# A change to a kernel

A Trainium2 kernel in raw Bass. Each change is traced through the code before it is run; then its result is given, and at the end why.

## The inputs

From the reference program:

~~~python
kernel_name = 'mk_seq_postln_d1_jaxref_r8_d150b4'
~~~

The reference program's inputs, by name, type and shape:

~~~text
L0_attn_x: float32 [16, 512, 128]
L0_attn_gamma: float32 [128]
L0_attn_w_q: float32 [128, 128]
L0_attn_w_kv: float32 [128, 256]
L0_attn_w_out: float32 [128, 128]
L0_ffn_w1_w: float32 [512, 128]
L0_ffn_w1_s: float32 [512]
L0_ffn_w2_w: float32 [512, 128]
L0_ffn_w2_s: float32 [512]
L0_ffn_h1_w: float32 [512, 512]
L0_ffn_h1_s: float32 [512]
L0_ffn_h2_w: float32 [512, 512]
L0_ffn_h2_s: float32 [512]
L0_ffn_w3_w: float32 [128, 512]
L0_ffn_w3_s: float32 [128]
~~~

## The kernel

This version passes the check below. Parts that the changes do not touch are left out, as marked.

~~~python
from contextlib import ExitStack
import concourse.bass as bass
from concourse import mybir
F32 = mybir.dt.float32
F32R = mybir.dt.float32r
ALU = mybir.AluOpType
ACT = mybir.ActivationFunctionType
AX = mybir.AxisListType
P = 128
H, DH = 8, 16
MAIN, PROD8, ONE, LIN = 128, 128, 136, 137
FEAT, DUP, HEAD = 153, 153, 160
SIG, DEN = 16, 17
VS = DH + 1
KV = P + H * VS
REST = FEAT - MAIN
LN_EPS, DEN_EPS, NORM_EPS = 1e-5, 1e-5, 1e-12
FRONT, MIDDLE, FFN, TAIL = range(4)
RING = (
    ("stateT", MIDDLE, 0), ("restT", MIDDLE, 1), ("xT", FRONT, 2), ("acc0", MIDDLE, 0), ("acc1", MIDDLE, 1),
    ("kv0", FRONT, 3), ("kv1", FRONT, 2), ("kv2", FRONT, 3), ("kv3", FRONT, 2), ("qT", FRONT, 0), ("out", MIDDLE, 1),
    ("sq0", FRONT, 2), ("sq1", FRONT, 1), ("rest0", FRONT, 3), ("sq2", FRONT, 0), ("sq3", FRONT, 2), ("sq4", FRONT, 1),
    ("rest1", FRONT, 3), ("sq5", FRONT, 0), ("sq6", FRONT, 2), ("state", FRONT, 1), ("sq7", FRONT, 3))
FPS = (
    ("a0", FFN, 0), ("b0", FFN, 1), ("a1", FFN, 2), ("b1", FFN, 3), ("a2", FFN, 0), ("b2", FFN, 1), ("a3", FFN, 2),
    ("b3", FFN, 3), ("yT", TAIL, 0), ("two0", FFN, 1), ("two1", FFN, 2), ("two2", FFN, 3), ("two3", FFN, 0),
    ("three0", FFN, 1), ("three1", FFN, 3), ("three2", FFN, 2), ("x1T", MIDDLE, 0), ("three3", FFN, 1), ("y", FFN, 3))
FIRST_ONLY = {"xT": 2}
ELSEWHERE = {(1, "kv2"), (1, "kv3"), (1, "qT")}
def is_positive(count):
    return not isinstance(count, int) or count > 0
def bank_of(table, what):
    return next(b for w, _, b in table if w == what)
def writes_before(table, batches, t, what, bank=None):
    if not isinstance(t, int):
        full = max([stage for _, stage, _ in table] + [FIRST_ONLY.get(w, 0) for w, _, _ in table])
        per_step = sum(bank in (None, b) and w not in FIRST_ONLY for w, _, b in table)
        return per_step * (t - full) + writes_before(table, batches, full, what, bank)
    at = [w for w, _, _ in table].index(what)
    return sum(bank in (None, b) and (step < t or n < at) and 0 <= step - stage < FIRST_ONLY.get(w, batches)
               and (step, w) not in ELSEWHERE
               for step in range(t + 1) for n, (w, stage, b) in enumerate(table))
def build(nc, x, xT, w_q, w_kv, w_out, w1t, w2t, h1t, h2t, w3t, scales, consts, sel_d, rn_rows, out):
    B, N, D = x.shape
    HID = w1t.shape[1]
    NT = N // P
    KT = HID // P
    assert D == P and H * DH == P and NT == 4 and KT == 4 and B % 2 == 0
    x_d = x.rearrange("b (p j) d -> b p j d", j=NT)
    x_res_d = x.rearrange("b (j p) d -> b p j d", j=NT)
# ... lines 51 to 53 left out
    with ExitStack() as ctx:
        def sb(name, shape, dt=F32):
            return ctx.enter_context(nc.sbuf_tensor(name, shape, dt))
        def sem(name):
            return ctx.enter_context(nc.semaphore(name))
        ring = ctx.enter_context(nc.psum_tensor("ring", [P, 4, 512], F32))
        fps = ctx.enter_context(nc.psum_tensor("fps", [P, 4, 512], F32))
        w_qkv_raw = sb("w_qkv_raw", [P, 3 * P])
        w_qkv = sb("w_qkv", [P, KV + P])
        w_qkv_hi = sb("w_qkv_hi", [P, KV + P], F32R)
        w_qkv_lo = sb("w_qkv_lo", [P, KV + P], F32R)
# ... lines 65 to 71 left out
        sel_raw = sb("sel_raw", [P, 5 * P])
        sel = sb("sel", [P, 5 * P], F32R)
# ... lines 74 to 80 left out
        WN = oh2 + KT * HID
        LOADS = (2, 1, 1, 1)
        w_parts = ((0, o3), (o3, oh1), (oh1, oh2), (oh2, WN))
        to_act = oh1 + 5 * N // 2
        CHECKS = ((0, o3, 0), (o3, oh1, 1), (oh1, to_act, 2), (to_act, oh2, 2), (oh2, WN, 3))
        w_hi = sb("w_hi", [P, WN], F32R)
        w_raw = sb("w_raw", [P, WN])
        x_nrm = sb("x_nrm", [P, NT, D])
# ... lines 89 to 92 left out
        rn = sb("rn", [P, NT])
        rn_row = sb("rn_row", [P, N])
        x_cols = sb("x_cols", [P, N])
        x_scaled = sb("x_scaled", [P, N])
        xn = sb("xn", [P, NT, D])
        xnT_hi = sb("xnT_hi", [P, N], F32R)
        xnT_lo = sb("xnT_lo", [P, N], F32R)
        v_one = sb("v_one", [P, NT, H, 2 * DH])
        phi_k = sb("phi_k", [P, NT, H, HEAD])
        k_half = sb("k_half", [P, 2, H])
        k_mid = sb("k_mid", [P, 2, H, DH])
        qT = [sb(f"qT{g}", [P, N], F32R) for g in range(2)]
# ... lines 105 to 122 left out
        x1T = [sb(f"x1T_{n}", [P, N], F32R) for n in ("hi", "lo")]
# ... lines 124 to 135 left out
        consts_loaded, scales_loaded, sel_loaded = sem("consts_loaded"), sem("scales_loaded"), sem("sel_loaded")
        sel_ready = sem("sel_ready")
        qkv_w_loaded, w_out_loaded = sem("qkv_w_loaded"), sem("w_out_loaded")
        ffn_w_loaded = [sem(f"ffn_w_loaded{n}") for n in range(4)]
        nrm_loaded, x1_nrm_loaded, res_loaded = sem("nrm_loaded"), sem("x1_nrm_loaded"), sem("res_loaded")
        cols_loaded, rn_stored, rn_row_loaded = sem("cols_loaded"), sem("rn_stored"), sem("rn_row_loaded")
        x_scaled_ready, x_lo_ready = sem("x_scaled_ready"), sem("x_lo_ready")
        stored = sem("stored")
        consts_set = sem("consts_set")
        qkv_w_ready = sem("qkv_w_ready")
        w_hi_ready = [sem(f"w_hi_ready{part}") for part in range(4)]
        front_full, front_free, q_front_ready = sem("front_full"), sem("front_free"), sem("q_front_ready")
        first_lo_ready, lo_sums_ready, lo_sums_added, lo_sum_ready = (
            sem(n) for n in ("first_lo_ready", "lo_sums_ready", "lo_sums_added", "lo_sum_ready"))
        sq_ready, ss_ready, ssc_ready, rn_ready, xn_ready = (
            sem(n) for n in ("sq_ready", "ss_ready", "ssc_ready", "rn_ready", "xn_ready"))
        x_hi_ready, q_hi_ready, q_lo_ready = sem("x_hi_ready"), sem("q_hi_ready"), sem("q_lo_ready")
        ring_full = sem("ring_full")
        ring_free = [sem(f"ring_free{b}") for b in range(4)]
        phi_k_ready, k_half_ready, k_mid_ready, k_small_ready = (
            sem(n) for n in ("phi_k_ready", "k_half_ready", "k_mid_ready", "k_small_ready"))
# ... lines 157 to 174 left out
        HALVES = (slice(0, N // 2), slice(N // 2, N))
        THREE_BANK, Y_BANK, YT_BANK = (1, 0), (3, 2), (1, 0)
        def peeled(step, t):
            step(t, t % 2, *(0 <= t - stage < B for stage in range(4)))
        def steps_from_2(eng, step):
            peeled(step, 2)
            with eng.Fori(0, B // 2 - 2) as r:
                for half in range(2):
                    step(2 * r + 3 + half, (1 + half) % 2, True, True, True, True)
            for t in range(B - 1, B + 3):
                peeled(step, t)
        def written(table, t, what):
            return writes_before(table, B, t, what) + 1
        def read(table, t, what):
            return writes_before(table, B, t, what, bank_of(table, what)) + 1
        def is_step(t, n):
            return isinstance(t, int) and t == n
        def x_tiles(t, tile):
            return tile[:, :] if t == 1 else tile[:, :].rearrange("c (p j) -> c j p", j=NT)
        def ring_tiles(t):
            bank = ring[:, bank_of(RING, "xT"), :]
            return bank if t == 1 else bank.rearrange("c (j p) -> c j p", j=NT)
        FRONT_BANK = {"kv2": 1, "kv3": 2, "qT": 3}
        def front_bank(t, what):
            return fps[:, FRONT_BANK[what], :] if is_step(t, 1) and what in FRONT_BANK else ring[:, bank_of(RING, what), :]
        def wait_kv(eng, t, j):
            if is_step(t, 1) and j >= 2:
                eng.wait_ge(front_free, j - 1)
            else:
                eng.wait_ge(ring_free[bank_of(RING, f"kv{j}")], read(RING, t, f"kv{j}"))
        W_CHUNKS = [(b - a) // N for a, b in w_parts]
        def weight_chunks(eng, part, chunks):
            eng.wait_ge(ffn_w_loaded[part], 16 * LOADS[part])
            for n in chunks:
                c = w_parts[part][0] + n * N
                yield w_hi[:, c:c + N], w_raw[:, c:c + N]
        def low_bits(a, b):
            return w_raw[:, a:b].bitcast(mybir.dt.uint16).rearrange("p (n two) -> p n two", two=2)[:, :, 0]
        def products(eng, j):
            base = phi_k[:, j, :, LIN:LIN + DH]
            part, (hs, hn), (es, en) = base.ap[0], base.ap[1], base.ap[2]
            fixed = bass.AP(base.tensor, base.offset, [part, [hs, hn], [0, 7], [es, en]])
            moved = bass.AP(base.tensor, base.offset + es, [part, [hs, hn], [1, 7], [es, en]])
            out = phi_k[:, j, :, DH:MAIN].rearrange("p h (s e) -> p h s e", e=DH)
            return eng.tensor_tensor(out, fixed, moved, ALU.mult)
        @block.sync
        def _(sp):
            sp.dma_start(x_nrm[:, :, :], x_d[0]).then_inc(nrm_loaded, 16)
            sp.dma_start(w_qkv_raw[:, 0:2 * P], w_kv).then_inc(qkv_w_loaded, 16)
            sp.dma_start(w_qkv_raw[:, 2 * P:], w_q).then_inc(qkv_w_loaded, 16)
            def load_ffn_weights(part, *weights):
                for o, w in weights:
                    k, n = w.shape[0] // P, w.shape[1]
                    sp.dma_start(w_raw[:, o:o + k * n].rearrange("p (k n) -> p k n", k=k),
                                 w.rearrange("(k p) n -> p k n", p=P)).then_inc(ffn_w_loaded[part], 16)
            def load_norm_parts(n):
                sp.wait_ge(sq_ready, n)
                sp.dma_start(x_nrm[:, :, :], x_d[bass.ds(n, 1)].rearrange("b p j d -> (b p) j d"))\
                    .then_inc(nrm_loaded, 16)
            def load_cols(n):
                if is_positive(n - 2):
                    sp.wait_ge(x_scaled_ready, n - 2)
                sp.dma_start(x_cols[:, :], xT[bass.ds(n, 1)].rearrange("b d n -> (b d) n")).then_inc(cols_loaded, 16)
            def spread_norms(n):
                sp.wait_ge(rn_ready, n + 1)
                sp.dma_start(rn_d, rn[:, :]).then_inc(rn_stored, 16)
                sp.wait_ge(rn_stored, 16 * (n - 1))
                sp.dma_start(rn_row[:, :], rn_all).then_inc(rn_row_loaded, 16)
            def load_residual(n):
                if is_positive(n):
                    sp.wait_ge(ring_free[bank_of(RING, "out")], read(RING, n, "out"))
                sp.dma_start(x_res[:, :, :], x_res_d[bass.ds(n, 1)].rearrange("b p j d -> (b p) j d"))\
                    .then_inc(res_loaded, 16)
            def step(t, par, front, middle, ffn, tail):
                if front and not is_step(t, B - 1):
                    if not is_step(t, 1):
                        load_norm_parts(t + 1)
                    load_cols(t + 1)
                    if not is_step(t, 1):
                        spread_norms(t + 1)
                if front:
                    load_residual(t)
                if is_step(t, 1):
                    spread_norms(2)
                if is_step(t, B + 2):
                    for half in range(2):
                        js = slice(2 * half, 2 * half + 2)
                        sp.wait_ge(z_scaled, half + 1)
                        sp.dma_start(out_d[B - 1][:, js, :], o_b[:, js, :]).then_inc(stored, 16)
                elif tail:
                    sp.wait_ge(out_ready, t - 2)
                    sp.dma_start(out_d[bass.ds(t - 3, 1)].rearrange("b p j d -> (b p) j d"), o_b[:, :, :])\
                        .then_inc(stored, 16)
            load_ffn_weights(0, (o1, w1t), (o2, w2t))
            load_ffn_weights(1, (o3, w3t))
            sp.dma_start(sel_raw[:, :], sel_d).then_inc(sel_loaded, 16)
            sp.dma_start(o_b[:, :, :], x_res_d[1]).then_inc(x1_nrm_loaded, 16)
            load_ffn_weights(2, (oh1, h1t))
            load_ffn_weights(3, (oh2, h2t))
            load_residual(0)
            sp.dma_start(w_o[:, :], w_out).then_inc(w_out_loaded, 16)
            sp.wait_ge(xn_ready, 1)
            sp.dma_start(x_nrm[:, :, :], x_d[2]).then_inc(nrm_loaded, 16)
            peeled(step, 1)
            steps_from_2(sp, step)
            sp.wait_ge(stored, 16 * (B + 1))
        @block.tensor
        def _(pe):
            def bank_wait(table, free, t, what):
                before = read(table, t, what) - 1
                if is_positive(before):
                    pe.wait_ge(free[bank_of(table, what)], before)
            def transpose_x(t):
                pe.wait_ge(xn_ready, t + 1)
                bank_wait(RING, ring_free, t, "xT")
                for j in range(NT):
                    mm = nc.tensor.transpose(ring[:, bank_of(RING, "xT"), j * P:(j + 1) * P], xn[:, j, :], ident)
                mm.then_inc(ring_full, 1)
                if is_step(t, 0):
                    keep_busy(256)
                    keep_busy(256)
            def project_kv(t, j):
                if j == 0 and not is_step(t, 0) and not is_step(t, 1):
                    pe.wait_ge(x_lo_ready, t - 1)
                elif j == 0:
                    pe.wait_ge(ring_free[bank_of(RING, "xT")], read(RING, t, "xT"))
                    if is_step(t, 0):
                        pe.wait_ge(qkv_w_ready, 7)
                if not (is_step(t, 1) and j >= 2):
                    bank_wait(RING, ring_free, t, f"kv{j}")
                for n, (x_part, w_part) in enumerate(((xnT_hi, w_qkv_hi), (xnT_hi, w_qkv_lo), (xnT_lo, w_qkv_hi))):
                    mm = nc.tensor.matmul(front_bank(t, f"kv{j}")[:, 0:KV], x_part[:, j * P:(j + 1) * P],
                                          w_part[:, 0:KV], start=(n == 0), stop=(n == 2))
                mm.then_inc(front_full if is_step(t, 1) and j >= 2 else ring_full, 1)
            def project_q(t):
                if not is_step(t, 1):
                    bank_wait(RING, ring_free, t, "qT")
                for n, (x_part, w_part) in enumerate(((xnT_hi, w_qkv_hi), (xnT_hi, w_qkv_lo), (xnT_lo, w_qkv_hi))):
                    mm = nc.tensor.matmul(front_bank(t, "qT"), w_part[:, KV:], x_part[:, :],
                                          start=(n == 0), stop=(n == 2))
                mm.then_inc(front_full if is_step(t, 1) else ring_full, 1)
            def wait_q_lo(t, g):
                if g == 0:
                    pe.wait_ge(q_lo_ready, t + 1)
                elif is_step(t, 1):
                    pe.wait_ge(q_front_ready, 1)
                else:
                    pe.wait_ge(ring_free[bank_of(RING, "qT")], read(RING, t, "qT"))
            def sums_of_q(t, f):
                g, l = f // 4, f % 4
                if f == 0 and is_step(t, 0):
                    pe.wait_ge(sel_ready, 1)
                if l == 0:
                    wait_q_lo(t, g)
                bank_wait(RING, ring_free, t, f"sq{f}")
                nc.tensor.matmul(ring[:, bank_of(RING, f"sq{f}"), :], sel[:, l * P:(l + 1) * P], qT[g][:, :],
                                 start=True, stop=True).then_inc(ring_full, 1)
                if is_step(t, 0) and 2 <= f < 7 or is_step(t, 1) and 2 <= f < 5:
                    keep_busy(P)
            def rest_of_q(t, g):
                wait_q_lo(t, g)
                bank_wait(RING, ring_free, t, f"rest{g}")
                nc.tensor.matmul(ring[:, bank_of(RING, f"rest{g}"), :], sel[:, 4 * P:5 * P], qT[g][:, :],
                                 start=True, stop=True).then_inc(ring_full, 1)
            def state(t, tiles=range(NT)):
                bank = bank_of(RING, "state")
                for j in tiles:
                    if j == 0:
                        bank_wait(RING, ring_free, t, "state")
                    pe.wait_ge(phi_k_ready, NT * t + j + 1)
                    pe.wait_ge(k_small_ready, 2 * t + j // 2 + 1)
# ... lines 346 to 351 left out
                if NT - 1 in tiles:
                    mm.then_inc(ring_full, 1)
            def transpose_state(t):
                pe.wait_ge(ring_free[bank_of(RING, "state")], read(RING, t - 1, "state"))
                bank_wait(RING, ring_free, t, "stateT")
                for g in range(2):
                    mm = nc.tensor.transpose(ring[:, bank_of(RING, "stateT"), g * P:(g + 1) * P],
                                             st[:, g, 0:MAIN], ident)
                mm.then_inc(ring_full, 1)
            def transpose_rest(t):
                pe.wait_ge(st_rest_ready, t)
                bank_wait(RING, ring_free, t, "restT")
                nc.tensor.transpose(ring[:, bank_of(RING, "restT"), 0:P],
                                    st_rest[:, :, :, :].rearrange("p g j f -> p (g j f)"), ident).then_inc(ring_full, 1)
            def apply_main(t):
                pe.wait_ge(ring_free[bank_of(RING, "stateT")], read(RING, t, "stateT"))
                for g in range(2):
                    bank_wait(RING, ring_free, t, f"acc{g}")
                for g in range(2):
                    for hh in range(4):
                        f = 4 * (hh // 2) + 2 * g + hh % 2
                        if (g, hh) == (1, 3):
                            pe.wait_ge(ring_free[bank_of(RING, "restT")], read(RING, t, "restT"))
                        nc.tensor.matmul(ring[32 * hh:32 * hh + 32, bank_of(RING, f"acc{g}"), :],
                                         w_main[:, g * P + 32 * hh:g * P + 32 * hh + 32], phiT[:, f, :],
# ... lines 377 to 385 left out
            def project_out(t):
                pe.wait_ge(att_ready, t)
                bank_wait(RING, ring_free, t, "out")
                for j in range(NT):
                    mm = nc.tensor.matmul(ring[:, bank_of(RING, "out"), j * P:(j + 1) * P],
                                          att[:, j * P:(j + 1) * P], w_o[:, :], start=True, stop=True)
                mm.then_inc(ring_full, 1)
            def transpose_x1(t, par):
                pe.wait_ge(x1_ready, t)
                bank_wait(FPS, f_free, t, "x1T")
                for j in range(NT):
                    mm = nc.tensor.transpose(fps[:, bank_of(FPS, "x1T"), j * P:(j + 1) * P], x1[par][:, j, :], ident)
                mm.then_inc(f_full, 1)
# ... lines 399 to 407 left out
            def layer1(t, m, in_full):
                for what, o in ((f"a{m}", o1), (f"b{m}", o2)):
                    bank_wait(FPS, f_free, t, what)
                    if what == "a0":
                        pe.wait_ge(f_free[bank_of(FPS, "x1T")], read(FPS, t - 1, "x1T"))
                    product(bank_of(FPS, what), o + m * P, x1T[0][:, :], x1T[1][:, :], True, True, in_full)\
                        .then_inc(f_full, 1)
# ... lines 415 to 429 left out
            def layer2(t, m, tiles, in_full):
                hidden(t, f"two{m}", oh1, HID, 0, None, m, tiles, in_full)
            def layer3(t, m, tiles, in_full):
                hidden(t, f"three{m}", oh2, HID, 1, "two", m, tiles, in_full)
            def layer4(t, tiles, in_full):
                hidden(t, "y", o3, D, 0, "three", 0, tiles, in_full)
            def transpose_y(t):
                pe.wait_ge(f_free[bank_of(FPS, "y")], read(FPS, t - 1, "y"))
                bank_wait(FPS, f_free, t, "yT")
                for j in range(NT):
                    mm = nc.tensor.transpose(fps[:, bank_of(FPS, "yT"), j * P:(j + 1) * P], yT[:, j * P:(j + 1) * P],
                                             ident)
                mm.then_inc(f_full, 1)
# ... lines 443 to 463 left out
            def last_transposes():
                for half in range(2):
                    pe.wait_ge(y_copied, half + 1)
                    for j in (2 * half, 2 * half + 1):
                        mm = nc.tensor.transpose(fps[:, YT_BANK[half], j * P:(j + 1) * P], yT[:, j * P:(j + 1) * P],
                                                 ident)
                    mm.then_inc(yT_full, 1)
            def steps_with(in_full):
                def step(t, par, front, middle, ffn, tail):
                    if is_step(t, 2):
# ... lines 474 to 481 left out
                        state(1, (0,))
                        pe.wait_ge(front_free, 2)
                        transpose_x1(1, 0)
                        sums_of_q(1, 5)
# ... lines 486 to 519 left out
                        project_kv(t, 2)
                        project_kv(t, 3)
                    if ffn:
                        layer2(t, 1, (0, 1, 2), in_full)
                        layer2(t, 0, (3,), in_full)
                        layer2(t, 1, (3,), in_full)
                    if front:
                        project_q(t)
                    if is_step(t, 0):
                        keep_busy(N)
                    if ffn:
                        layer2(t, 2, (0, 1, 2), in_full)
                    if middle:
                        project_out(t)
                    if ffn:
                        layer2(t, 2, (3,), in_full)
                        layer2(t, 3, (0, 1, 2, 3), in_full)
                    if front:
                        sums_of_q(t, 0)
# ... lines 539 to 587 left out
            def keep_busy(columns, bank=0, ones=v_one[:, :, :, :].rearrange("p j h e -> p (j h e)")):
                nc.tensor.matmul(fps[:, bank, 0:columns], ones[:, 0:P], ones[:, 0:columns], start=True, stop=True)
# ... lines 590 to 616 left out
        def _(act):
            def square(t):
                if is_step(t, 1):
                    act.wait_ge(x1_nrm_loaded, 16)
                elif is_step(t, 0):
                    act.wait_ge(nrm_loaded, 16)
                else:
                    act.wait_ge(nrm_loaded, 16 * t)
                if is_positive(t):
                    act.wait_ge(ss_ready, t)
                nc.scalar.activation(sq[:, :, :], o_b if is_step(t, 1) else x_nrm[:, :, :], ACT.Square)\
                    .then_inc(sq_ready, 1)
            def ring_copy(t, what, out, in_, scale=1.0, last=True):
                act.wait_ge(ring_full, written(RING, t, what))
                op = nc.scalar.activation(out, in_, ACT.Copy, scale=scale)
                if last:
                    op.then_inc(ring_free[bank_of(RING, what)], 1)
            def x_hi(t):
                act.wait_ge(ring_full, written(RING, t, "xT"))
                nc.scalar.activation(x_tiles(t, xnT_hi), ring_tiles(t), ACT.Copy).then_inc(x_hi_ready, 1)
            def copy_kv(t, j):
                bank = front_bank(t, f"kv{j}")
                k = bank[:, 0:P].rearrange("p (h e) -> p h e", e=DH)
                v = bank[:, P:KV].rearrange("p (h e) -> p h e", e=VS)
                if is_step(t, 1) and j >= 2:
                    act.wait_ge(front_full, j - 1)
                else:
                    act.wait_ge(ring_full, written(RING, t, f"kv{j}"))
                nc.scalar.activation(phi_k[:, j, :, LIN:LIN + DH], k, ACT.Copy)
                nc.scalar.activation(phi_k[:, j, :, DUP:HEAD], k[:, :, 0:HEAD - DUP], ACT.Copy)
                nc.scalar.activation(v_one[:, j, :, 0:VS], v, ACT.Copy)\
                    .then_inc(front_free if is_step(t, 1) and j >= 2 else ring_free[bank_of(RING, f"kv{j}")], 1)
            def copy_q(t):
                if is_step(t, 1):
                    act.wait_ge(front_full, 3)
                else:
                    act.wait_ge(ring_full, written(RING, t, "qT"))
                bank = front_bank(t, "qT")
                nc.scalar.activation(qT[0][0:64, :], bank[0:64, :], ACT.Copy).then_inc(q_hi_ready, 1)
                nc.scalar.activation(qT[1][64:P, :], bank[64:P, :], ACT.Copy).then_inc(q_hi_ready, 1)
            def square_sums(t, *tiles):
                for f in tiles:
                    act.wait_ge(ring_full, written(RING, t, f"sq{f}"))
                    bank = bank_of(RING, f"sq{f}")
                    nc.scalar.activation(phiT[:, f, :], ring[:, bank, :], ACT.Square).then_inc(ring_free[bank], 1)
            def square_rest(t, g):
                bank = bank_of(RING, f"rest{g}")
                act.wait_ge(ring_full, written(RING, t, f"rest{g}"))
                nc.scalar.activation(restq[g][:, :], ring[:, bank, :], ACT.Square, bias=shift_c)\
                    .then_inc(ring_free[bank], 1)
            def x1_hi(t):
                act.wait_ge(f_full, written(FPS, t, "x1T"))
                nc.scalar.activation(x1T[0][:, :], fps[:, bank_of(FPS, "x1T"), :], ACT.Copy).then_inc(x1hi_ready, 1)
            def weights_low_bits(n):
                a, b, part = CHECKS[n]
                for loaded in range(1, part + 1):
                    act.wait_ge(ffn_w_loaded[loaded], 16 * LOADS[loaded])
                if n > 1:
                    act.wait_ge(lo_sums_ready, n - 1)
                unused = hid[1][1][:, :, :].rearrange("p k n -> p (k n)")
                nc.scalar.activation(unused[:, 0:b - a], low_bits(a, b), ACT.Copy, accum_out=lo_sums[:, n:n + 1])\
                    .then_inc(lo_sums_ready, 1)
            def round_weights(part, chunks):
                for rounded, raw in weight_chunks(act, part, chunks):
                    nc.scalar.activation(rounded, raw, ACT.Copy).then_inc(w_hi_ready[part], 1)
            def state_copy(t):
                ring_copy(t, "state", st[:, :, :].rearrange("p g f -> p (g f)"),
                          ring[:, bank_of(RING, "state"), 0:2 * FEAT])
            def load_table(function, source=half_c):
                nc.scalar.activation(table_use[:, :], source, function)
            def silu(t, m):
                act.wait_ge(f_full, written(FPS, t, f"a{m}"))
                if m >= 2:
                    act.wait_ge(f_free[bank_of(FPS, f"b{m - 2}")], read(FPS, t, f"b{m - 2}"))
                nc.scalar.activation(gate[:, m % 2, :], fps[:, bank_of(FPS, f"a{m}"), :], ACT.Silu,
                                     scale=s1_c[:, m:m + 1]).then_inc(f_free[bank_of(FPS, f"a{m}")], 1)
            def gate_hi(t, m):
                act.wait_ge(f_free[bank_of(FPS, f"b{m}")], read(FPS, t, f"b{m}"))
                nc.scalar.activation(hid[0][0][:, m, :], h32[:, m, :], ACT.Copy).then_inc(hi_ready, 1)
# ... lines 696 to 704 left out
            def last_gelu(t):
                for half, cols in enumerate(HALVES):
                    act.wait_ge(half_full, half + 1)
                    bank = fps[:, THREE_BANK[half], 0:N // 2]
                    nc.scalar.activation(hid[0][0][:, 3, cols], bank, ACT.Gelu, scale=hs2_c[:, 3:4])\
                        .then_inc(half_hi_ready, 1)
                    nc.scalar.activation(bank, bank, ACT.Gelu, scale=hs2_c[:, 3:4]).then_inc(half_gelu_ready, 1)
            def last_copy():
                for half, cols in enumerate(HALVES):
                    act.wait_ge(y_full, half + 1)
                    nc.scalar.activation(yT[:, cols], fps[:, Y_BANK[half], 0:N // 2], ACT.Copy, scale=s3_c)\
                        .then_inc(y_copied, 1)
            def copy_y(t):
                act.wait_ge(f_full, written(FPS, t, "y"))
                nc.scalar.activation(yT[:, :], fps[:, bank_of(FPS, "y"), :], ACT.Copy, scale=s3_c)\
                    .then_inc(f_free[bank_of(FPS, "y")], 1)
            def step(t, par, front, middle, ffn, tail):
# ... lines 722 to 735 left out
                if middle:
                    square_sums(t - 1, 7)
                if ffn and not is_step(t, 2):
                    silu(t, 1)
                if middle:
                    ring_copy(t, "stateT", w_main[:, :], ring[:, bank_of(RING, "stateT"), 0:2 * P], half_c)
                    ring_copy(t, "restT", w_rest[:, :], ring[:, bank_of(RING, "restT"), 0:P])
                if is_step(t, 0) or is_step(t, 1):
                    x_hi(t)
                if is_step(t, 0):
                    act.wait_ge(sel_loaded, 16)
                    nc.scalar.activation(sel[:, :], sel_raw[:, :], ACT.Copy).then_inc(sel_ready, 1)
                if is_step(t, 1):
                    weights_low_bits(2)
                if ffn:
                    gate_hi(t, 0)
                    silu(t, 2)
                    gate_hi(t, 1)
                    silu(t, 3)
                    gate_hi(t, 2)
                    gate_hi(t, 3)
                if front:
                    copy_kv(t, 0)
                    copy_kv(t, 1)
                if ffn:
                    load_table(ACT.Gelu)
                if is_step(t, 1):
                    copy_q(t)
                if front:
                    copy_kv(t, 2)
                if is_step(t, 0):
                    copy_q(t)
                if front:
                    copy_kv(t, 3)
                if ffn and front and not is_step(t, B - 1):
                    square(t + 1)
                if ffn:
                    gelu(t, 0, 0)
                    gelu(t, 0, 1)
                if front and not is_step(t, 0) and not is_step(t, 1):
                    copy_q(t)
# ... lines 777 to 815 left out
                if front and not is_step(t, 0) and not is_step(t, 1):
                    square_sums(t, 6)
                if middle and not is_step(t, 1):
                    load_table(ACT.Silu)
            act.dma_start(col[:, :], scales).then_inc(scales_loaded, 16)
            act.dma_start(const[:, :], consts).then_inc(consts_loaded, 16)
            act.wait_ge(consts_set, 1)
            load_table(ACT.Square, v_one[:, 0, 0, 0:1])
            square(0)
            act.wait_ge(consts_loaded, 16)
            peeled(step, 0)
            peeled(step, 1)
            act.wait_ge(scales_loaded, 16)
            steps_from_2(act, step)
        @block.vector
        def _(dve):
            def sum_squares(t):
                dve.wait_ge(sq_ready, t + 1)
                nc.vector.tensor_reduce(ss[:, :], sq[:, :, :], AX.X, ALU.add).then_inc(ss_ready, 1)
                dve.wait_ge(ss_ready, t + 1)
                if is_positive(t):
                    dve.wait_ge(rn_ready, t)
                nc.vector.tensor_scalar(ssc[:, :], ss[:, :], NORM_EPS ** 2, 1.0 / D, ALU.max, ALU.mult)\
                    .then_inc(ssc_ready, 1)
            def phi_k_main(t, j):
                wait_kv(dve, t, j)
                products(nc.vector, j).then_inc(phi_k_ready, 1)
            def x_lo(t):
                bank = bank_of(RING, "xT")
                dve.wait_ge(x_hi_ready, t + 1)
                nc.vector.tensor_tensor(x_tiles(t, xnT_lo), ring_tiles(t), x_tiles(t, xnT_hi).bitcast(F32), ALU.subtract)\
                    .then_inc(ring_free[bank], 1)
            def q_lo(t, *groups):
                bank = front_bank(t, "qT")
                if 0 in groups:
                    dve.wait_ge(q_hi_ready, 2 * t + 1)
                    nc.vector.tensor_tensor(qT[0][64:P, :], bank[0:64, :], qT[0][0:64, :].bitcast(F32),
                                            ALU.subtract).then_inc(q_lo_ready, 1)
                if 1 in groups:
                    dve.wait_ge(q_hi_ready, 2 * t + 2)
                    nc.vector.tensor_tensor(qT[1][0:64, :], bank[64:P, :], qT[1][64:P, :].bitcast(F32),
                                            ALU.subtract)\
                        .then_inc(q_front_ready if is_step(t, 1) else ring_free[bank_of(RING, "qT")], 1)
            def normalise(t):
                for g in range(2):
                    bank = bank_of(RING, f"acc{g}")
                    dve.wait_ge(ring_full, written(RING, t, f"acc{g}"))
                    nc.vector.transpose(num_tok[:, g * N:(g + 1) * N], ring[:, bank, :]).then_inc(ring_free[bank], 1)
                num = num_tok.rearrange("p (g b e) -> p g b e", g=2, e=32)
                for g in range(2):
                    dve.wait_ge(ring_free[bank_of(RING, f"acc{g}")], read(RING, t, f"acc{g}"))
                nc.vector.tensor_scalar(den[:, :, :], num[:, :, :, DEN], DEN_EPS, None, ALU.max).then_inc(den_ready, 1)
                dve.wait_ge(den_ready, t)
# ... lines 869 to 875 left out
            def norm_scale(n, sm, mv2, rs, s_mv, s_rs, dst, ready):
                dve.wait_ge(s_mv, n + 1)
                dve.wait_ge(s_rs, n + 1)
                for j in range(NT):
                    op = nc.vector.tensor_scalar(dst[:, j, :], sm[:, j, :], mv2[:, j, 0:1], rs[:, j:j + 1],
                                                 ALU.subtract, ALU.mult)
                op.then_inc(ready, 1)
            def sum_x1(t):
                bank = bank_of(RING, "out")
                dve.wait_ge(res_loaded, 16 * t)
                dve.wait_ge(ring_full, written(RING, t, "out"))
                nc.vector.tensor_tensor(x1p[:, :, :].rearrange("p j d -> p (j d)"),
                                        x_res[:, :, :].rearrange("p j d -> p (j d)"), ring[:, bank, :],
                                        ALU.add).then_inc(ring_free[bank], 1)
# ... lines 890 to 917 left out
            def scale_z(t):
                if is_positive(t - 3):
                    dve.wait_ge(stored, 16 * (t - 3))
                norm_scale(t - 3, z, zmv, zrstd, zmv_ready, zrstd_ready, o_b, out_ready)
            def x1_lo(t):
                bank = bank_of(FPS, "x1T")
                dve.wait_ge(x1hi_ready, t)
                nc.vector.tensor_tensor(x1T[1][:, :], fps[:, bank, :], x1T[0][:, :].bitcast(F32),
                                        ALU.subtract).then_inc(f_free[bank], 1)
            def gate_mult(t, m):
                a, b = f"a{m}", f"b{m}"
                dve.wait_ge(f_full, written(FPS, t, b))
                dve.wait_ge(f_free[bank_of(FPS, a)], read(FPS, t, a))
                nc.vector.scalar_tensor_tensor(out=h32[:, m, :], in0=fps[:, bank_of(FPS, b), :],
                                               scalar=s2_c[:, m:m + 1], in1=gate[:, m % 2, :], op0=ALU.mult,
                                               op1=ALU.mult).then_inc(f_free[bank_of(FPS, b)], 1)
            def gate_lo(t, m):
                dve.wait_ge(hi_ready, KT * (t - 2) + m + 1)
                nc.vector.tensor_tensor(hid[0][1][:, m, :], h32[:, m, :], hid[0][0][:, m, :].bitcast(F32),
                                        ALU.subtract).then_inc(split_ready, 1)
            def gelu_tile(t, layer, m):
                bank = bank_of(FPS, f"{('two', 'three')[layer]}{m}")
                hi, lo = hid[1 - layer][0][:, m, :], hid[1 - layer][1][:, m, :]
                dve.wait_ge(gelu_ready, 2 * KT * (t - 2) + KT * layer + m + 1)
                nc.vector.tensor_tensor(lo, fps[:, bank, :], hi.bitcast(F32), ALU.subtract)\
                    .then_inc(f_free[bank], 1)
            def last_lo():
                for half, cols in enumerate(HALVES):
                    dve.wait_ge(half_gelu_ready, half + 1)
                    nc.vector.tensor_tensor(hid[0][1][:, 3, cols], fps[:, THREE_BANK[half], 0:N // 2],
                                            hid[0][0][:, 3, cols].bitcast(F32), ALU.subtract).then_inc(half_lo_ready, 1)
# ... lines 949 to 1033 left out
            def square_sums(t, f):
                bank = bank_of(RING, f"sq{f}")
                dve.wait_ge(ring_full, written(RING, t, f"sq{f}"))
                nc.vector.tensor_copy(phiT[:, f, :], ring[:, bank, :]).then_inc(sum_copied, 1)
                dve.wait_ge(sum_copied, 1)
                nc.vector.tensor_tensor(phiT[:, f, :], phiT[:, f, :], ring[:, bank, :], ALU.mult)\
                    .then_inc(ring_free[bank], 1)
            def round_weights(part, chunks):
                for rounded, raw in weight_chunks(dve, part, chunks):
                    nc.vector.tensor_copy(rounded, raw).then_inc(w_hi_ready[part], 1)
            def most_low_bits(n):
                a, b, part = CHECKS[n]
                dve.wait_ge(ffn_w_loaded[part], 16 * LOADS[part])
                nc.vector.tensor_reduce(lo_sums[:, n:n + 1], low_bits(a, b), AX.X, ALU.max).then_inc(first_lo_ready, 1)
            def first_step():
                x_lo(0)
                most_low_bits(0)
                phi_k_main(0, 0)
                phi_k_main(0, 1)
                q_lo(0, 0, 1)
                phi_k_main(0, 2)
                phi_k_main(0, 3)
                sum_squares(1)
                square_sums(0, 6)
            def second_step():
                most_low_bits(3)
                most_low_bits(4)
                round_weights(0, range(2))
                x_lo(1)
                dve.wait_ge(lo_sums_added, 1)
# ... lines 1064 to 1080 left out
            w_v = w_qkv[:, P:KV].rearrange("p (h e) -> p h e", e=VS)
            nc.vector.tensor_scalar(w_qkv[:, 0:P], w_qkv_raw[:, 0:P], gam_c, None, ALU.mult).then_inc(qkv_w_ready, 1)
            nc.vector.tensor_scalar(w_v[:, :, 0:DH], w_qkv_raw[:, P:2 * P].rearrange("p (h e) -> p h e", e=DH), gam_c,
                                    None, ALU.mult).then_inc(qkv_w_ready, 1)
            nc.vector.tensor_scalar(w_qkv[:, KV:], w_qkv_raw[:, 2 * P:], gam_c, DH ** -0.5, ALU.mult, ALU.mult)\
                .then_inc(qkv_w_ready, 1)
            dve.wait_ge(qkv_w_ready, 3)
            nc.vector.tensor_reduce(w_sum[:, :], w_qkv[:, 0:P].rearrange("p (h e) -> p h e", e=DH), AX.X, ALU.add)\
                .then_inc(qkv_w_ready, 1)
            dve.wait_ge(qkv_w_ready, 4)
            nc.vector.tensor_scalar(w_v[:, :, SIG], w_sum[:, :], 0.5, None, ALU.mult).then_inc(qkv_w_ready, 1)
            dve.wait_ge(qkv_w_ready, 5)
            nc.vector.tensor_copy(w_qkv_hi[:, :], w_qkv[:, :]).then_inc(qkv_w_ready, 1)
            dve.wait_ge(qkv_w_ready, 6)
            nc.vector.tensor_tensor(w_qkv_lo[:, :], w_qkv[:, :], w_qkv_hi[:, :].bitcast(F32), ALU.subtract)\
                .then_inc(qkv_w_ready, 1)
            first_step()
            second_step()
            steps_from_2(dve, step)
        @block.gpsimd
        def _(pool):
            def norm_of_x(t):
                pool.wait_ge(ssc_ready, t + 1)
                if is_positive(t - 2):
                    pool.wait_ge(rn_stored, 16 * (t - 2))
                nc.gpsimd.tensor_tensor(rn[:, :], ssc[:, :], neg_half, ALU.pow).then_inc(rn_ready, 1)
            def normed_x(t, x_part):
                norm_of_x(t)
                pool.wait_ge(rn_ready, t + 1)
                if is_positive(t):
                    pool.wait_ge(ring_full, written(RING, t - 1, "xT"))
                nc.gpsimd.tensor_tensor(xn[:, :, :], x_part, rn[:, :].unsqueeze(2).to_broadcast([P, NT, D]), ALU.mult)\
                    .then_inc(xn_ready, 1)
            def normed_cols(t):
                pool.wait_ge(cols_loaded, 16 * (t - 1))
                pool.wait_ge(rn_row_loaded, 16 * (t - 1))
                pool.wait_ge(ring_full, written(RING, t - 1, "qT"))
                nc.gpsimd.tensor_tensor(xnT_hi[:, :], x_cols[:, :], rn_row[:, :], ALU.mult).then_inc(x_hi_ready, 1)
                nc.gpsimd.tensor_tensor(x_scaled[:, :], x_cols[:, :], rn_row[:, :], ALU.mult).then_inc(x_scaled_ready, 1)
                pool.wait_ge(x_scaled_ready, t - 1)
                pool.wait_ge(x_hi_ready, t + 1)
                nc.gpsimd.tensor_tensor(xnT_lo[:, :], x_scaled[:, :], xnT_hi[:, :].bitcast(F32), ALU.subtract)\
                    .then_inc(x_lo_ready, 1)
            def k_small(t, pair):
# ... lines 1125 to 1131 left out
                nc.gpsimd.tensor_tensor(k_half[:, :, :], half_sum, neg_half[:, 0:2].unsqueeze(2).to_broadcast([P, 2, H]),
                                        ALU.subtract).then_inc(k_half_ready, 1)
                nc.gpsimd.tensor_tensor(phi_k[:, j0:j0 + 2, :, ONE], ones, half_sum, ALU.subtract)
                pool.wait_ge(k_half_ready, 2 * t + pair + 1)
                nc.gpsimd.tensor_tensor(k_mid[:, :, :, :], k, k_half[:, :, :].unsqueeze(3).to_broadcast([P, 2, H, DH]),
                                        ALU.subtract).then_inc(k_mid_ready, 1)
                nc.gpsimd.tensor_tensor(phi_k[:, j0:j0 + 2, :, PROD8:PROD8 + 8], k[:, :, :, 0:8], k[:, :, :, 8:16],
                                        ALU.mult)
# ... lines 1140 to 1142 left out
            def spread_rest(t):
                pool.wait_ge(ring_free[bank_of(RING, "state")], read(RING, t - 1, "state"))
                nc.gpsimd.tensor_tensor(st_rest[:, :, :, 0:REST],
                                        st[:, :, MAIN:FEAT].unsqueeze(2).to_broadcast([P, 2, 2, REST]),
                                        mask_rest.unsqueeze(1).to_broadcast([P, 2, 2, REST]), ALU.mult)\
                    .then_inc(st_rest_ready, 1)
            def round_weights(part, chunks):
                for rounded, raw in weight_chunks(pool, part, chunks):
                    nc.gpsimd.tensor_copy(rounded, raw).then_inc(w_hi_ready[part], 1)
            def inv_std(n, var_ready, var, rs, rs_ready):
                pool.wait_ge(var_ready, n + 1)
                nc.gpsimd.tensor_tensor(rs[:, :], var[:, :], neg_half[:, :], ALU.pow).then_inc(rs_ready, 1)
# ... lines 1155 to 1190 left out
def kernel(**inputs):
# ... lines 1192 to 1209 left out
    scale = _np.where(rest == ONE - MAIN, 1.0, 0.5)
# ... lines 1211 to 1224 left out
    for name, arr in data.items():
        arrays[f"in_{name}"] = arr
        args.append(nc.dram_tensor(f"in_{name}", arr.shape, _mybir.dt.from_np(arr.dtype), kind="ExternalInput").ap())
    args.append(nc.dram_tensor("rn_rows", [512], _mybir.dt.float32).ap())
    args.append(nc.dram_tensor("out_0", data["x"].shape, _mybir.dt.float32, kind="ExternalOutput").ap())
# ... lines 1230 to 1233 left out
~~~

## The check

Each version is built for the chip and then run in the instruction-level simulator with its race detector on. The run must end, and the outputs must be finite and agree with the reference within bounds. A version can fail by a data race, a semaphore race, a deadlock, NaN or inf, wrong values, a read of memory that it has not written, or a refusal by the build. The simulator fills memory that was never written with NaN and refuses most reads of bytes that still belong to an earlier tile.

## Change 1, to the kernel above

~~~diff
--- before.py
+++ after.py
@@ -26,7 +26,7 @@
     ("b3", FFN, 3), ("yT", TAIL, 0), ("two0", FFN, 1), ("two1", FFN, 2), ("two2", FFN, 3), ("two3", FFN, 0),
     ("three0", FFN, 1), ("three1", FFN, 3), ("three2", FFN, 2), ("x1T", MIDDLE, 0), ("three3", FFN, 1), ("y", FFN, 3))
 FIRST_ONLY = {"xT": 2}
-ELSEWHERE = {(1, "kv2"), (1, "kv3"), (1, "qT")}
+ELSEWHERE = {(0, "kv0"), (0, "kv1"), (0, "kv2"), (1, "kv2"), (1, "kv3"), (1, "qT")}
 def is_positive(count):
     return not isinstance(count, int) or count > 0
 def bank_of(table, what):
@@ -144,6 +144,8 @@
         consts_set = sem("consts_set")
         qkv_w_ready = sem("qkv_w_ready")
         w_hi_ready = [sem(f"w_hi_ready{part}") for part in range(4)]
+        raw_cols_loaded, raw_hi_ready, raw_lo_ready = sem("raw_cols_loaded"), sem("raw_hi_ready"), sem("raw_lo_ready")
+        raw_kv_full, raw_kv_free = sem("raw_kv_full"), sem("raw_kv_free")
         front_full, front_free, q_front_ready = sem("front_full"), sem("front_free"), sem("q_front_ready")
         first_lo_ready, lo_sums_ready, lo_sums_added, lo_sum_ready = (
             sem(n) for n in ("first_lo_ready", "lo_sums_ready", "lo_sums_added", "lo_sum_ready"))
@@ -190,16 +192,21 @@
         def is_step(t, n):
             return isinstance(t, int) and t == n
         def x_tiles(t, tile):
-            return tile[:, :] if t == 1 else tile[:, :].rearrange("c (p j) -> c j p", j=NT)
+            return tile[:, :]
         def ring_tiles(t):
             bank = ring[:, bank_of(RING, "xT"), :]
-            return bank if t == 1 else bank.rearrange("c (j p) -> c j p", j=NT)
+            return bank
         FRONT_BANK = {"kv2": 1, "kv3": 2, "qT": 3}
+        RAW_BANK = {"kv0": 1, "kv1": 2, "kv2": 3}
         def front_bank(t, what):
+            if is_step(t, 0) and what in RAW_BANK:
+                return fps[:, RAW_BANK[what], :]
             return fps[:, FRONT_BANK[what], :] if is_step(t, 1) and what in FRONT_BANK else ring[:, bank_of(RING, what), :]
         def wait_kv(eng, t, j):
             if is_step(t, 1) and j >= 2:
                 eng.wait_ge(front_free, j - 1)
+            elif is_step(t, 0) and j < 3:
+                eng.wait_ge(raw_kv_free, j + 1)
             else:
                 eng.wait_ge(ring_free[bank_of(RING, f"kv{j}")], read(RING, t, f"kv{j}"))
         W_CHUNKS = [(b - a) // N for a, b in w_parts]
@@ -219,9 +226,10 @@
             return eng.tensor_tensor(out, fixed, moved, ALU.mult)
         @block.sync
         def _(sp):
-            sp.dma_start(x_nrm[:, :, :], x_d[0]).then_inc(nrm_loaded, 16)
+            sp.dma_start(x_nrm[:, :, :], x_res_d[0]).then_inc(nrm_loaded, 16)
             sp.dma_start(w_qkv_raw[:, 0:2 * P], w_kv).then_inc(qkv_w_loaded, 16)
             sp.dma_start(w_qkv_raw[:, 2 * P:], w_q).then_inc(qkv_w_loaded, 16)
+            sp.dma_start(x_cols[:, :], xT[0]).then_inc(raw_cols_loaded, 16)
             def load_ffn_weights(part, *weights):
                 for o, w in weights:
                     k, n = w.shape[0] // P, w.shape[1]
@@ -234,6 +242,8 @@
             def load_cols(n):
                 if is_positive(n - 2):
                     sp.wait_ge(x_scaled_ready, n - 2)
+                else:
+                    sp.wait_ge(raw_lo_ready, 1)
                 sp.dma_start(x_cols[:, :], xT[bass.ds(n, 1)].rearrange("b d n -> (b d) n")).then_inc(cols_loaded, 16)
             def spread_norms(n):
                 sp.wait_ge(rn_ready, n + 1)
@@ -290,23 +300,29 @@
                 for j in range(NT):
                     mm = nc.tensor.transpose(ring[:, bank_of(RING, "xT"), j * P:(j + 1) * P], xn[:, j, :], ident)
                 mm.then_inc(ring_full, 1)
-                if is_step(t, 0):
-                    keep_busy(256)
-                    keep_busy(256)
             def project_kv(t, j):
                 if j == 0 and not is_step(t, 0) and not is_step(t, 1):
                     pe.wait_ge(x_lo_ready, t - 1)
+                elif j == 0 and is_step(t, 1):
+                    pe.wait_ge(ring_free[bank_of(RING, "xT")], read(RING, t, "xT"))
+                    pe.wait_ge(raw_kv_free, 3)
                 elif j == 0:
-                    pe.wait_ge(ring_free[bank_of(RING, "xT")], read(RING, t, "xT"))
-                    if is_step(t, 0):
-                        pe.wait_ge(qkv_w_ready, 7)
-                if not (is_step(t, 1) and j >= 2):
+                    pe.wait_ge(raw_hi_ready, 1)
+                    pe.wait_ge(raw_lo_ready, 1)
+                    pe.wait_ge(qkv_w_ready, 7)
+                if not (is_step(t, 1) and j >= 2 or is_step(t, 0) and j < 3):
                     bank_wait(RING, ring_free, t, f"kv{j}")
-                for n, (x_part, w_part) in enumerate(((xnT_hi, w_qkv_hi), (xnT_hi, w_qkv_lo), (xnT_lo, w_qkv_hi))):
+                x_hi, x_lo = x1T if is_step(t, 0) else (xnT_hi, xnT_lo)
+                for n, (x_part, w_part) in enumerate(((x_hi, w_qkv_hi), (x_hi, w_qkv_lo), (x_lo, w_qkv_hi))):
                     mm = nc.tensor.matmul(front_bank(t, f"kv{j}")[:, 0:KV], x_part[:, j * P:(j + 1) * P],
                                           w_part[:, 0:KV], start=(n == 0), stop=(n == 2))
-                mm.then_inc(front_full if is_step(t, 1) and j >= 2 else ring_full, 1)
+                if is_step(t, 0) and j < 3:
+                    mm.then_inc(raw_kv_full, 1)
+                else:
+                    mm.then_inc(front_full if is_step(t, 1) and j >= 2 else ring_full, 1)
             def project_q(t):
+                if is_step(t, 0):
+                    pe.wait_ge(ring_free[bank_of(RING, "xT")], read(RING, t, "xT"))
                 if not is_step(t, 1):
                     bank_wait(RING, ring_free, t, "qT")
                 for n, (x_part, w_part) in enumerate(((xnT_hi, w_qkv_hi), (xnT_hi, w_qkv_lo), (xnT_lo, w_qkv_hi))):
@@ -638,14 +654,23 @@
                 bank = front_bank(t, f"kv{j}")
                 k = bank[:, 0:P].rearrange("p (h e) -> p h e", e=DH)
                 v = bank[:, P:KV].rearrange("p (h e) -> p h e", e=VS)
+                scale, free = 1.0, ring_free[bank_of(RING, f"kv{j}")]
                 if is_step(t, 1) and j >= 2:
                     act.wait_ge(front_full, j - 1)
+                    free = front_free
+                elif is_step(t, 0):
+                    act.wait_ge(rn_ready, 1)
+                    scale = rn[:, j:j + 1]
+                    if j < 3:
+                        act.wait_ge(raw_kv_full, j + 1)
+                        free = raw_kv_free
+                    else:
+                        act.wait_ge(ring_full, written(RING, t, f"kv{j}"))
                 else:
                     act.wait_ge(ring_full, written(RING, t, f"kv{j}"))
-                nc.scalar.activation(phi_k[:, j, :, LIN:LIN + DH], k, ACT.Copy)
-                nc.scalar.activation(phi_k[:, j, :, DUP:HEAD], k[:, :, 0:HEAD - DUP], ACT.Copy)
-                nc.scalar.activation(v_one[:, j, :, 0:VS], v, ACT.Copy)\
-                    .then_inc(front_free if is_step(t, 1) and j >= 2 else ring_free[bank_of(RING, f"kv{j}")], 1)
+                nc.scalar.activation(phi_k[:, j, :, LIN:LIN + DH], k, ACT.Copy, scale=scale)
+                nc.scalar.activation(phi_k[:, j, :, DUP:HEAD], k[:, :, 0:HEAD - DUP], ACT.Copy, scale=scale)
+                nc.scalar.activation(v_one[:, j, :, 0:VS], v, ACT.Copy, scale=scale).then_inc(free, 1)
             def copy_q(t):
                 if is_step(t, 1):
                     act.wait_ge(front_full, 3)
@@ -742,9 +767,6 @@
                     ring_copy(t, "restT", w_rest[:, :], ring[:, bank_of(RING, "restT"), 0:P])
                 if is_step(t, 0) or is_step(t, 1):
                     x_hi(t)
-                if is_step(t, 0):
-                    act.wait_ge(sel_loaded, 16)
-                    nc.scalar.activation(sel[:, :], sel_raw[:, :], ACT.Copy).then_inc(sel_ready, 1)
                 if is_step(t, 1):
                     weights_low_bits(2)
                 if ffn:
@@ -764,6 +786,8 @@
                 if front:
                     copy_kv(t, 2)
                 if is_step(t, 0):
+                    act.wait_ge(sel_loaded, 16)
+                    nc.scalar.activation(sel[:, :], sel_raw[:, :], ACT.Copy).then_inc(sel_ready, 1)
                     copy_q(t)
                 if front:
                     copy_kv(t, 3)
@@ -822,7 +846,11 @@
             act.wait_ge(consts_set, 1)
             load_table(ACT.Square, v_one[:, 0, 0, 0:1])
             square(0)
+            act.wait_ge(raw_cols_loaded, 16)
+            nc.scalar.activation(x1T[0][:, :], x_cols[:, :], ACT.Copy).then_inc(raw_hi_ready, 1)
             act.wait_ge(consts_loaded, 16)
+            act.wait_ge(qkv_w_ready, 5)
+            nc.scalar.activation(w_qkv_hi[:, :], w_qkv[:, :], ACT.Copy).then_inc(qkv_w_ready, 1)
             peeled(step, 0)
             peeled(step, 1)
             act.wait_ge(scales_loaded, 16)
@@ -1047,10 +1075,10 @@
                 nc.vector.tensor_reduce(lo_sums[:, n:n + 1], low_bits(a, b), AX.X, ALU.max).then_inc(first_lo_ready, 1)
             def first_step():
                 x_lo(0)
-                most_low_bits(0)
                 phi_k_main(0, 0)
                 phi_k_main(0, 1)
                 q_lo(0, 0, 1)
+                most_low_bits(0)
                 phi_k_main(0, 2)
                 phi_k_main(0, 3)
                 sum_squares(1)
@@ -1090,7 +1118,9 @@
             dve.wait_ge(qkv_w_ready, 4)
             nc.vector.tensor_scalar(w_v[:, :, SIG], w_sum[:, :], 0.5, None, ALU.mult).then_inc(qkv_w_ready, 1)
             dve.wait_ge(qkv_w_ready, 5)
-            nc.vector.tensor_copy(w_qkv_hi[:, :], w_qkv[:, :]).then_inc(qkv_w_ready, 1)
+            dve.wait_ge(raw_hi_ready, 1)
+            nc.vector.tensor_tensor(x1T[1][:, :], x_cols[:, :], x1T[0][:, :].bitcast(F32), ALU.subtract)\
+                .then_inc(raw_lo_ready, 1)
             dve.wait_ge(qkv_w_ready, 6)
             nc.vector.tensor_tensor(w_qkv_lo[:, :], w_qkv[:, :], w_qkv_hi[:, :].bitcast(F32), ALU.subtract)\
                 .then_inc(qkv_w_ready, 1)
~~~

### Trace

1. The diff in order.
 - `ELSEWHERE` gains (0,kv0), (0,kv1), (0,kv2), so ring counts change.
 - Five semaphores are added: `raw_cols_loaded`, `raw_hi_ready`, `raw_lo_ready`, `raw_kv_full`, `raw_kv_free`.
 - `x_tiles` and `ring_tiles` become plain views. `RAW_BANK` sends kv0..kv2 of step 0 to fps banks 1, 2, 3. `wait_kv` follows.
 - Sync: `x_nrm` is loaded from `x_res_d[0]`; `x_cols` from `xT[0]`; `load_cols` gains a wait.
 - PE: two `keep_busy(256)` calls go; `project_kv` of step 0 reads `x1T`; `project_q(0)` waits for xT.
 - ACT: `copy_kv(0, j)` scales by `rn[:, j:j+1]`; the `sel` copy moves; ACT writes `x1T[0]` and `w_qkv_hi`.
 - DVE: `most_low_bits(0)` moves; DVE writes `x1T[1]` in place of `w_qkv_hi`.

2. Token order. `x_res_d` is "(j p)", so `rn[p, j]` belongs to token 128j+p. `xT[0]` is in natural order and `x_part[:, j*P:(j+1)*P]` takes tokens 128j to 128j+127, so output partition p is token 128j+p. The scale matches its row. Transposed `xn[:, j, :]` lands at columns 128j of the ring, natural order again, so the plain `x_tiles` is right for t=0 and t=1. Projection is linear, and the SIG column (0.5 times the k sum) scales with it. A [P,1] scale on ACT is a legal pointer operand.

3. Ring counts at t=0. The ring now has xT (bank 2), kv3 (bank 2), qT (bank 0). `written` gives xT 1, kv3 2, qT 3. `bank_wait` for kv3 is `ring_free[2]` ≥ 1, raised by `x_lo(0)`. qT in bank 0 has nothing before it, so its `bank_wait` emits nothing. sq0 then needs `ring_free[2]` ≥ 2, raised by `copy_kv(0,3)`. rest0 in bank 3 needs none, and nothing used that bank. The counts agree.

4. Weights. DVE raises `qkv_w_ready` to 5, ACT waits 5 and raises it to 6, DVE waits 6 and raises it to 7, PE waits 7. Each threshold has one possible incrementer. Could it be a cycle? ACT's `square(0)` and its `x1T[0]` copy precede the wait for 5 and depend only on loads and the initial constants in the printed lines. DVE's wait on `raw_hi_ready` is met by that earlier ACT copy. No cycle appears.

5. `x1T` and `x_cols`. PE waits `raw_hi_ready` and `raw_lo_ready`, so both parts are written before the matmuls. `x1_hi` later rewrites `x1T[0]` only after PE's x1 transpose, and matmuls complete in program order per the Trainium skill's TensorE page. `load_cols(2)` has n-2=0 and takes the new `raw_lo_ready` branch; `raw_lo_ready` follows both reads of `x_cols`. For n=3 on, `x_scaled_ready` covers it.

6. Does `norm_of_x(1)` overwrite `rn` while ACT still scales by it? Pool waits `ssc_ready` 2, from `sum_squares(1)`, which DVE runs after `phi_k_main(0, 3)`. That waits `ring_free[2]` for kv3, incremented by the last activation of `copy_kv(0,3)`. ACT is FIFO and that is its last use of rn for batch 0. Closed by `wait_kv(dve, t, j)`.

7. fps banks. Raw kv uses banks 1, 2, 3; `keep_busy` writes bank 0. Step 1 puts kv2 in bank 1, kv3 in 2, qT in 3, after `pe.wait_ge(raw_kv_free, 3)` at j==0. No bank conflict there.

8. Removed waits. Formerly kv2(0) shared ring bank 3 with kv0(0), and kv3(0) shared bank 2 with kv1(0). PE's `bank_wait` therefore held it until `copy_kv(0,0)` and `copy_kv(0,1)` had finished. Those waits ordered more than PSUM: which later PE instruction reads what these copies write? `keep_busy` reads `v_one` flattened. One j takes H·2·DH = 256 columns, so `keep_busy(N)`, 512 columns, reads `v_one[:, 0:2]`, all of j=0 and j=1. `copy_kv` writes `v_one[:, j, :, 0:VS]`, which lies within those bytes.

9. Following `keep_busy(N)` at step 0. The printed sequence is `project_kv(t, 2)`, `project_kv(t, 3)`, `project_q(t)`, then `if is_step(t, 0): keep_busy(N)`. PE's waits up to there in the new version:
 - kv0: `raw_hi_ready` 1, `raw_lo_ready` 1, `qkv_w_ready` 7.
 - kv1, kv2: none.
 - kv3: `ring_free[2]` ≥ 1, from `x_lo(0)`.
 - q: `ring_free[2]` ≥ 1 again; bank 0 has no wait.
 `x_lo(0)` follows `x_hi(0)` on ACT, and ACT runs `x_hi(0)` before `copy_kv(0, 0)`. None of these increments follows either copy. `raw_kv_free` is waited by PE only in step 1.

10. Is the order forced the other way, with the copy after the read? `copy_kv(0,0)` waits `rn_ready` 1 and `raw_kv_full` 1, and `copy_kv(0,1)` waits `raw_kv_full` 2. Both counts are raised by matmuls issued before `keep_busy(N)`, and `keep_busy` increments nothing. So ACT's writes of `v_one` at j=0 and j=1 and PE's reads are unordered in both directions. They can overlap: ACT starts three activations per tile after `x_hi(0)`, while PE proceeds as soon as `x_lo(0)` ends.

11. Could hidden PE lines (486 to 519) supply the order? They precede `project_kv(t, 2)` and are unchanged, so they cannot name `raw_kv_free`. The old ring_free counts for kv0 and kv1 no longer exist. A wait on a later product of step 0, such as q_lo, would need `project_q(0)`, still to come. So such a wait is unlikely there.

12. Remaining `keep_busy(P)` calls in `sums_of_q(0, f)` follow `wait_q_lo`, which follows `copy_q(0)`, itself after `copy_kv(0,2)` on ACT. Those are ordered. Removing the two `keep_busy(256)` calls removes their reads of `v_one` j=0, but leaves the 512-column one.

13. Moving `sel` loses nothing: PE waits `sel_ready` 1 before sq0. `most_low_bits(0)` moved within DVE also keeps its load wait.

14. Weighing: layout, counts, weights, `rn` and fps banks close. The one fault is PE's read of `v_one` in `keep_busy(N)` against ACT's `copy_kv(0,0)` and `copy_kv(0,1)`. Its result is discarded, so values would likely be right, but the race detector sees an unordered read and write of the same SBUF. The forecast is a data race on `v_one`.

Verdict before the run: it fails with a data race (chance of passing: 7 in 100).

### Result

The version failed with a data race.

~~~text
RaceCondition: Single-core race (core 0)
READ(v_one) without proper synchronization with prior op WRITE(v_one) which is Activation instruction #10, but this READ is only synchronized with Activation instructions through #7.
Prior Instruction I-3684 : ACT Activation out=[dt.float32@v_one_set:[[1024, 128], [32, 8], [1, 17]]] in=[dt.float32@fps_set+640:[[2048, 128], [1, 136]], 0, dt.float32@rn_set:[[4, 128], [1, 1]], 0] func=ActivationFunctionType.Copy  update:S[raw_kv_free]++1
Current Instruction I-208 :  PE Matmult out=[dt.float32@fps_set:[[2048, 128], [1, 512]]] in=[dt.float32@v_one_set:[[1024, 128], [1, 512]], dt.float32@v_one_set:[[1024, 128], [1, 128]]] start_tensor_calc=True stop_tensor_calc=True tile_size=(128, 128) tile_position=(0, 0) 
~~~

## Trying a fix

Steps 8 to 10 found it. Activation #10 reads `fps_set+640`, so it is the `v_one` write of `copy_kv(0,0)`. The 512-column Matmult is `keep_busy(N)`, ordered only through #7. Its read also covers j=1, so PE needs `raw_kv_free` at 2.

~~~diff
--- before.py
+++ after.py
@@ -543,4 +543,5 @@
                         project_q(t)
                     if is_step(t, 0):
+                        pe.wait_ge(raw_kv_free, 2)
                         keep_busy(N)
                     if ffn:
~~~

Count 2 follows the last activations of `copy_kv(0,0)` and `copy_kv(0,1)`, whose tiles, j=0 and j=1, are the 512 columns read. Both copies need only products issued earlier on PE, so no cycle arises. The third increment comes later on ACT, after the two counted, so the wait is safe. `copy_kv(0,2)` writes from column 512 on and does not overlap. The remaining risk is a second fault in left-out lines that this race hid. Chance of passing: 87 in 100.

The patched version passed the check.

The run confirms that `raw_kv_free` at 2 before `keep_busy(N)` removes the reported race and brings no deadlock; the patched version was not run on a chip. The patch cures the fault. It gives up PE's freedom to pass this matmul before both copies end. The forecast's "Both copies need only products issued earlier on PE" is too narrow: both also wait for `rn_ready` 1, raised by Pool, and the run ended.

## Why change 1 failed

The rule that decides the case is that an unordered read and write of the same SBUF bytes is a race. It comes from the message, and the Trainium skill's architecture page calls it a real hazard. Before the change, the `bank_wait` for kv2 and kv3, on ring banks 3 and 2, held PE until the copies of kv0 and kv1 had ended. Here the product lands in fps bank 0 and is discarded, so on a chip the output is likely unharmed (not run).

The trace in hindsight. The forecast was right. Steps 8 to 10 decided it: the lost `bank_wait` order, the 512-column read, and no order in either direction. Step 9's list of PE's waits omits `xn_ready` 1 in `transpose_x(0)`, which Pool raises without waiting for either copy, so its conclusion stands. Step 11 argued about left-out lines; the result settles that they held no such wait. Step 4 took the initial constants partly from unprinted lines, and the patched version settles that the weight chain completes. The message names the `copy_kv(0,0)` write; the overlap with `copy_kv(0,1)` follows from the code only.

To carry over. When a change moves tiles to other PSUM banks or semaphores, list every later instruction of the waiting engine that relied on the old bank wait for SBUF order, dummy warm-up matmuls and the full width of their operands included.
